# A change to a kernel

A Trainium2 kernel in raw Bass. Each change is traced through the code before it is run; then its result is given, and at the end why.

## The inputs

From the reference program:

~~~python
kernel_name = 'mk_decoder_preln_d1_seqx_r4_1d04b8'
~~~

The reference program's inputs, by name, type and shape:

~~~text
x: float32 [4, 512, 256]
ctx_512: float32 [4, 1024, 128]
L0_attn_in_proj_w: float32 [1024, 256]
L0_attn_conv_w: float32 [512, 1, 4]
L0_attn_conv_b: float32 [512]
L0_attn_x_proj_w: float32 [96, 512]
L0_attn_dt_proj_w: float32 [512, 64]
L0_attn_dt_proj_b: float32 [512]
L0_attn_A_log: float32 [512, 16]
L0_attn_D: float32 [512]
L0_attn_out_proj_w: float32 [256, 512]
L0_xattn_Wk: float32 [256, 256]
L0_xattn_bk: float32 [256]
L0_xattn_Wq: float32 [256, 256]
L0_xattn_bq: float32 [256]
L0_xattn_Wv: float32 [256, 256]
L0_xattn_bv: float32 [256]
L0_xattn_Wck: float32 [128, 256]
L0_xattn_bck: float32 [256]
L0_xattn_Wcq: float32 [256, 256]
L0_xattn_bcq: float32 [256]
L0_xattn_Wcv: float32 [128, 256]
L0_xattn_bcv: float32 [256]
L0_xattn_Wp: float32 [256, 256]
L0_xattn_bp: float32 [256]
L0_ffn_ln_gamma: float32 [256]
L0_ffn_ln_beta: float32 [256]
L0_ffn_abel_w: float32 [256, 256]
L0_ffn_abel_b: float32 [256]
L0_ffn_moe_gate_w: float32 [256, 8]
L0_ffn_moe_gate_b: float32 [8]
L0_ffn_ew1: float32 [8, 256, 512]
L0_ffn_eb1: float32 [8, 512]
L0_ffn_ew2: float32 [8, 512, 256]
L0_ffn_eb2: float32 [8, 256]
L0_ffn_gens: float32 [3, 256, 256]
L0_ffn_gc_w: float32 [512, 1]
L0_ffn_gc_b: float32 [1]
~~~

## The kernel

This version passes the check below. Parts that the changes do not touch are left out, as marked.

~~~python
import concourse.bass as bass
from concourse import mybir
from contextlib import ExitStack
from math import factorial
F32 = mybir.dt.float32
BF16 = mybir.dt.bfloat16
I32 = mybir.dt.int32
ALU = mybir.AluOpType
ACT = mybir.ActivationFunctionType
AXX = mybir.AxisListType.X
P = 128
NB, T, DM = 4, 512, 256
TC, CC = 1024, 128
TT = T // P
KM = DM // P
DI, NS, DCONV, RK = 512, 16, 4, 64
DT = DI // P
H, HD = 16, 16
HG = 4
NG = H // HG
VW = 32
SK = 6 * HD
SR = SK + 3
NPAR = 3
NPT = 9
NE, HID = 8, 512
HT = HID // P
NGEN, SQUARINGS = 3, 6
TOPK = 2
RT = 256
RS = RT // P
CAP = NB * T
NTILE = (TOPK * NB * T + NE * (RT - 1)) // RT
SPARE = NTILE - TOPK * NB * T // RT
ROWS = NE * CAP + SPARE * RT
EPS = 1e-5
# ... lines 37 to 45 stand in the diff
    kept_abel = nc.dram_tensor("kept_abel", (NB, T, DM), F32).ap()
    kept_sel = nc.dram_tensor("kept_sel", (NB, NE, T), F32).ap()
    kept_route = nc.dram_tensor("kept_route", (NB, P, 5 * TT), F32).ap()
    with ExitStack() as ctx:
        sems = []
        def sb(name, shape, dt=F32):
            return ctx.enter_context(nc.sbuf_tensor(name, shape, dt))
        def sem(name):
            s = ctx.enter_context(nc.semaphore(name))
            sems.append(s)
            return s
        PS = ctx.enter_context(nc.psum_tensor("PS", [P, 8, 512], F32))
        def bank(i):
            return PS[:, i, :]
        in_w = sb("in_w", [P, KM, 2 * DI])
        conv_w = sb("conv_w", [P, DT, DCONV])
        conv_b = sb("conv_b", [P, DT])
        xproj_w = sb("xproj_w", [P, DT, RK + 2 * NS])
        dt_w = sb("dt_w", [RK, DI])
        dt_b = sb("dt_b", [P, DT])
        A_neg = sb("A_neg", [P, DT, NS])
        D_skip = sb("D_skip", [P, DT])
        out_w = sb("out_w", [P, DT, DM])
        wq = sb("wq", [P, KM, DM])
        wk = sb("wk", [P, KM, DM])
        wv = sb("wv", [P, KM, DM])
        wcq = sb("wcq", [P, KM, DM])
        wck = sb("wck", [P, DM])
        wcv = sb("wcv", [P, DM])
        bqk = sb("bqk", [P, 4, KM])
        bv = sb("bv", [P, DM])
        bcv = sb("bcv", [P, DM])
        wp = sb("wp", [P, NG, DM])
        bp = sb("bp", [P, DM])
        gam = sb("gam", [P, KM])
        bet = sb("bet", [P, KM])
        abw = sb("abw", [P, KM, DM + NE])
        abb = sb("abb", [P, DM + NE])
        eb1 = sb("eb1", [P, NE, HT])
        eb2 = sb("eb2", [NE, DM])
        gcw = sb("gcw", [P, 2 * DM])
        gcb = sb("gcb", [P, 1])
        Wrot = sb("Wrot", [P, KM, DM])
        ident = sb("ident", [P, P])
        identb = sb("identb", [P, P], BF16)
        mask_qk = sb("mask_qk", [P, P], BF16)
        mask_kq = sb("mask_kq", [P, P], BF16)
        den_sel = sb("den_sel", [P, P])
        bc_sel = sb("bc_sel", [6 * NS, NS, P], BF16)
        eps_t = sb("eps_t", [P, 1])
        before = sb("before", [P, P], BF16)
        ones = sb("ones", [P, P], BF16)
        nil = sb("nil", [P, DM])
        base = sb("base", [P, NE])
        x_sb = sb("x_sb", [P, TT, DM])
        x1 = sb("x1", [P, TT, DM])
        xn = sb("xn", [P, TT, DM])
        xT = sb("xT", [P, KM, T])
        ctxT = sb("ctxT", [P, TC])
        stats = sb("stats", [P, TT, 6])
        mv = sb("mv", [P, TT, 2])
        rs = sb("rs", [P, 4, TT])
# ... lines 108 to 114 stand in the diff
        mrest = sb("mrest", [HG, T])
        m8 = sb("m8", [P, TT, 8])
        sel = sb("sel", [P, TT, NE])
        sel_ex = sb("sel_ex", [P, TT, NE])
        sel_e2 = sb("sel_e2", [P, TT, 1])
        s_gt = sb("s_gt", [P, TT, NE])
        s_eq = sb("s_eq", [P, TT, NE])
        s_one = sb("s_one", [P, TT, 1])
        s_zero = sb("s_zero", [P, NE])
        s_den = sb("s_den", [P, TT, 1])
        selT = sb("selT", [NE, T])
        gate = sb("gate", [P, 3, TT])
        maskb = sb("maskb", [P, TT, NE], BF16)
        s_pos = sb("s_pos", [P, TT, NE])
        s_nth = sb("s_nth", [P, TT, NE])
        route = sb("route", [P, 5, TT])
        row_f = sb("row_f", [P, TOPK, TT])
        fstats = sb("fstats", [P, TT, 6])
        fmv = sb("fmv", [P, TT, 2])
        fvar = sb("fvar", [P, 2, TT])
        froot = sb("froot", [P, 2, 3, TT])
        table_at = sb("table_at", [P, 1])
        NAR = 29696
        arena = sb("arena", [P, NAR])
        used = [0]
        def ar(n, dt=F32):
            words = n if dt == F32 else n // 2
            v = arena[:, used[0]:used[0] + words]
            used[0] += words
            assert used[0] <= NAR, used[0]
            return v if dt == F32 else v.bitcast(dt)
        def ar_start(at=0):
            used[0] = at
# ... lines 148 to 167 left out
        def chain(eng, s):
            count = [0]
            def link(ins):
                count[0] += 1
                ins.then_inc(s, 1)
                eng.wait_ge(s, count[0])
            link.sem, link.count = s, count
            return link
        ar_start()
        A_raw = ar(DT * NS).rearrange("p (k n) -> p k n", k=DT)
# ... lines 178 to 187 left out
        LATER = [
# ... lines 189 to 199 left out
            (bv[:], w["bv"].partition_broadcast(P)),
            (bcv[:], w["bcv"].partition_broadcast(P)),
            (bp[:], w["bp"].partition_broadcast(P)),
# ... lines 203 to 206 left out
            (abb[:, 0:DM], w["abel_b"].partition_broadcast(P)),
            (abb[:, DM:DM + NE], w["moe_gate_b"].partition_broadcast(P)),
            (eb1[:], w["eb1"]),
            (eb2[:], w["eb2"]),
            (gcw[:], w["gc_w"].rearrange("n o -> (n o)").partition_broadcast(P)),
            (gcb[:], w["gc_b"].partition_broadcast(P)),
        ]
        def constants(pool):
# ... lines 215 to 218 left out
            for part in range(3):
                link(nc.gpsimd.affine_select(out=bc_sel[:], in_=bc_sel[:], compare_op=ALU.not_equal, fill=1.0,
                                             base=-2 * NS * part - NS, pattern=[[-1, NS], [0, P]], channel_multiplier=1))
# ... lines 222 to 226 left out
                                         pattern=[[-1, P]], channel_multiplier=1))
            link(nc.gpsimd.affine_select(out=mask_kq[:], in_=mask_kq[:], compare_op=ALU.is_ge, fill=MASKED, base=0,
                                         pattern=[[1, P]], channel_multiplier=-1))
            link(nc.gpsimd.memset(den_sel[:], 0.0))
            v = den_sel[:].rearrange("p (a c) -> p a c", c=32)
            link(nc.gpsimd.affine_select(out=v, in_=v, compare_op=ALU.not_equal, fill=1.0, base=-HD,
                                         pattern=[[-32, 4], [0, 32]], channel_multiplier=1))
            nc.gpsimd.memset(eps_t[:], EPS).then_inc(const_ready, 1)
            for e in range(NE):
                nc.gpsimd.memset(base[:, e:e + 1], float(e * CAP))
            nc.gpsimd.memset(before[:], 0.0).then_inc(route_const, 1)
            nc.gpsimd.memset(ones[:], 1.0).then_inc(route_const, 1)
            pool.wait_ge(route_const, 2)
            nc.gpsimd.affine_select(out=before[:], in_=ones[:], compare_op=ALU.is_ge, fill=0.0, base=-1,
                                    pattern=[[1, P]], channel_multiplier=-1).then_inc(route_const, 1)
        with nc.Block() as block:
            @block.sync
            def _(sp):
                sp.dma_start(x_sb[:], x_in[0].rearrange("(t p) n -> p t n", p=P)).then_inc(x_loaded, 16)
                sp.dma_start(A_raw, w["A_log"].rearrange("(k p) n -> p k n", p=P)).then_inc(load_a, 16)
                for o, i in FIRST:
                    sp.dma_start(o, i).then_inc(load_w, 16)
            @block.gpsimd
            def _(pool):
                nc.gpsimd.memset(ident[:], 0.0).then_inc(id_ready, 1)
                pool.wait_ge(id_ready, 1)
                nc.gpsimd.affine_select(out=ident[:], in_=ident[:], compare_op=ALU.not_equal, fill=1.0, base=0,
                                        pattern=[[-1, P]], channel_multiplier=1).then_inc(id_ready, 1)
            @block.scalar
            def _(act):
                act.wait_ge(load_a, 16)
                nc.scalar.activation(A_neg[:], A_raw, ACT.Exp).then_inc(a_ready, 1)
                act.wait_ge(a_ready, 1)
# ... lines 260 to 266 stand in the diff
            stored dve_chain1 fxn_ready fxT_mm fxT_ready res_read fchain kept route_ready mask_ready rank_mm
            back rest_back tables numbered moved rows_mm rowsT_ready eo_ready summed diffed act_chain1
            dve_chain2 dve_chain3 act_chain3 pool_chain4 dve_chain4 den_ready""".split()
        S = {n: sem(n) for n in names}
        parts_stored = [sem(f"parts_stored{i}") for i in range(NPT)]
        brow_in = [sem(f"brow_in{j}") for j in range(4)]
        stack_in = [sem(f"stack_in{g}") for g in range(NG)]
        max_rows = [[sem(f"max_rows{g}_{side}") for side in ("context", "causal")] for g in range(NG)]
        weights_in = [sem(f"weights_in{i}") for i in range(3)]
        rows_back = [sem(f"rows_back{i}") for i in range(4)]
        eo_stored = [sem(f"eo_stored{i}") for i in range(3)]
        picked_in = [sem(f"picked_in{i}") for i in range(8)]
        def four(n=T):
            return ar(DT * n).rearrange("p (k n) -> p k n", k=DT)
        def stack(n):
            return ar(HG * n, BF16).rearrange("p (h n) -> p h n", h=HG)
        ar_start()
        delta, u, xs, zs = four(), four(), four(), four()
        scan_at = used[0]
        ar_start(scan_at + NS * T)
        xp, xc, tmp = four(T + 4), four(), four()
        ar_start(scan_at)
        Brow = ar(NS * T).rearrange("p (n t) -> p n t", n=NS)
        half = lambda: ar(2 * T).rearrange("p (k n) -> p k n", k=2)
        b_sb = [half(), half()]
        g_sb = [half(), half()]
# ... lines 293 to 298 stand in the diff
        pt = [ar(3 * T, BF16).rearrange("p (k n) -> p k n", k=3) for _ in range(4)]
        pre_at = used[0]
        V = ar(TT * H * VW).rearrange("p (t h d) -> p t h d", t=TT, h=H)
        VC = ar(2 * TT * H * VW).rearrange("p (t h d) -> p t h d", t=2 * TT, h=H)
        KC = [stack(TC) for _ in range(NPAR)]
        NPR = 8
        probs_at = used[0]
        probs = [ar(T) for _ in range(NPR)]
        ar_start(probs_at)
        pt += [ar(3 * T, BF16).rearrange("p (k n) -> p k n", k=3) for _ in range(NPT - 4)]
        ar_start()
        Q = [stack(T) for _ in range(NPAR)]
        K = [stack(T) for _ in range(NPAR)]
        C = [stack(T) for _ in range(NPAR)]
        YT = [ar(T) for _ in range(NG)]
        yt_end = used[0]
        Y1, Y2, R1, R2 = ar(T), ar(T), ar(T), ar(T)
        assert used[0] <= pre_at
        ar_start(scan_at + NS * T + DT * (3 * T + 4))
        ab = ar(TT * (DM + NE)).rearrange("p (t n) -> p t n", t=TT)
        xnF = ar(TT * DM).rearrange("p (t n) -> p t n", t=TT)
        xn2 = ar(TT * DM).rearrange("p (t n) -> p t n", t=TT)
        xTF = ar(KM * T).rearrange("p (k n) -> p k n", k=KM)
        dots = ar(DM)
        NWB, NXB = 3, 4
        ar_start()
        ew1 = [ar(KM * HID).rearrange("p (k n) -> p k n", k=KM) for _ in range(NWB)]
        ew2 = [ar(HT * DM).rearrange("p (k n) -> p k n", k=HT) for _ in range(NWB)]
        rows = [ar(RS * DM).rearrange("p (r n) -> p r n", r=RS) for _ in range(NXB)]
        rowsT = [ar(KM * RT).rearrange("p (k n) -> p k n", k=KM) for _ in range(2)]
        hid = [ar(HT * RT).rearrange("p (k n) -> p k n", k=HT) for _ in range(2)]
        eo = [ar(RS * DM).rearrange("p (r n) -> p r n", r=RS) for _ in range(3)]
        NGB = 8
# ... lines 332 to 395 left out
                                               ident[:])
                    if t == TT - 1:
                        last.then_inc(S["xT_mm"], 1)
        def load_stack(sp, g, i):
            x, dst, parts, n = ((2, C, Q_PART, T), (3, KC, K_PART, TC), (0, Q, Q_PART, T), (1, K, K_PART, T))[i]
            heads = slice(g * HG, (g + 1) * HG)
            for j, part in enumerate(parts):
                sp.dma_start(dst[g % NPAR][j * HD:(j + 1) * HD],
                             qkv_dram[x, part, heads, :, 0:n].rearrange("h d t -> d h t"))\
                    .then_inc(stack_in[g], 16)
        def load_stacks(sp, g):
            for i in range(4):
                load_stack(sp, g, i)
        def tok(t):
            return slice(t * P, (t + 1) * P)
        for b in range(NB + 1):
            begins, ends = b < NB, b >= 1
            with nc.Block() as block:
                @block.sync
                def _(sp):
                    def keep(dst, src):
                        sp.dma_start(dst, src).then_inc(S["kept"], 16)
                    if b == 0:
                        sp.dma_start(ctxT[:], ctx_t[0]).then_inc(ctx_loaded, 16)
                        for o, i in LATER:
                            sp.dma_start(o, i).then_inc(load_later, 16)
                    if begins:
                        sp.wait_ge(S["b_src_ready"], 1)
                        if ends:
                            sp.wait_ge(S["wp_mm"], TT)
                        sp.dma_start(b_rows, b_src[:]).then_inc(S["b_stored"], 16)
                        sp.wait_ge(S["b_stored"], 16)
# ... lines 428 to 433 stand in the diff
                        sp.wait_ge(S["abel_ready"], 1)
                        keep(kept_abel[b - 1].rearrange("(t p) n -> p t n", p=P), ab[:, :, 0:DM])
                        sp.wait_ge(S["res_added"], 2)
                        keep(kept_res[b - 1].rearrange("(t p) n -> p t n", p=P), x1[:])
                        sp.wait_ge(S["route_ready"], TT + 2)
                        keep(kept_route[b - 1], route[:].rearrange("p f t -> p (f t)"))
                        if not begins:
                            sp.wait_ge(S["kept"], 4 * 16)
                @block.gpsimd
                def _(pool):
                    if b == 0:
                        constants(pool)
                    if ends:
                        pool.wait_ge(S["fxn_ready"], TT)
                        nc.gpsimd.tensor_tensor(x1[:], x1[:], xnF, ALU.add).then_inc(S["res_added"], 1)
                        pool.wait_ge(S["fxn_ready"], 2 * TT)
                        pool.wait_ge(S["route_ready"], 1)
                        for t in range(TT):
                            for j in range(TOPK):
                                nc.gpsimd.indirect_dma_start(
                                    rows_in, bass.IndirectOffsetOnAxis(ap=route[:, j, t:t + 1].bitcast(I32), axis=0),
                                    xn2[:, t, :], None).then_inc(rows_stored, 16)
                        pool.wait_ge(S["res_added"], 1)
                        pool.wait_ge(S["abel_ready"], 1)
                        nc.gpsimd.tensor_tensor(x1[:], x1[:], ab[:, :, 0:DM], ALU.add).then_inc(S["res_added"], 1)
                        pool.wait_ge(rows_stored, 16 * TOPK * TT * b)
                @block.tensor
                def _(pe):
                    def project():
                        for t in range(TT):
                            o = bank(5 + t % 3)[:, (t // 3) * DM:(t // 3 + 1) * DM]
                            if t == 3:
# ... lines 466 to 516 left out
                    if begins:
                        pe.wait_ge(S["xp_ready"], DT)
                        for k in range(DT):
                            pe.wait_ge(S["xs_ready"], k + 1)
                            last = mm(bank(0)[0:RK + 2 * NS], xproj_w[:, k, :], xs[:, k, :], k == 0, k == DT - 1)
                        last.then_inc(S["xdbl_mm"], 1)
                        pe.wait_ge(S["dtin_ready"], 1)
                        for m in range(DT):
                            pe.wait_ge(S["z_ready"], m + 1)
                            mm(bank(1 + m), dt_w[:, m * P:(m + 1) * P], dtin[:], True, True).then_inc(S["dt_mm"], 1)
                    if ends:
                        abel()
                        count()
                @block.scalar
                def _(act):
                    link = chain(act, S["act_chain1"])
                    def columns():
                        act.wait_ge(S["fxT_mm"], 2)
                        nc.scalar.activation(xTF[:, 0, :], bank(5), ACT.Identity, bias=bet[:, 0:1], scale=gam[:, 0:1])\
                            .then_inc(S["fxT_ready"], 1)
                    if begins:
                        act.wait_ge(S["xT_mm"], 2)
                        nc.scalar.activation(xT[:, 0, :], bank(0), ACT.Copy).then_inc(S["xT_ready"], 1)
                        for m in range(DT):
                            act.wait_ge(S["inproj_mm"], m + 1)
                            nc.scalar.activation(xp[:, m, 3:3 + T], bank((2 + m) % 5), ACT.Copy).then_inc(S["xp_ready"], 1)
                        for m in range(DT):
                            act.wait_ge(S["xc_ready"], m + 1)
                            nc.scalar.activation(xs[:, m, :], xc[:, m, :], ACT.Silu).then_inc(S["xs_ready"], 1)
                            act.wait_ge(S["inproj_mm"], DT + m + 1)
                            nc.scalar.activation(zs[:, m, :], bank((6 + m) % 5), ACT.Silu).then_inc(S["z_ready"], 1)
                        if b == 0:
                            act.wait_ge(load_w, 16 * len(FIRST))
                        nc.scalar.activation(table_at[:], dt_b[:, 0:1], ACT.Exp)
                    if ends:
                        columns()
# ... lines 553 to 559 stand in the diff
                            nc.scalar.activation(tmp[:, m, :], bank(1 + m), ACT.Abs, bias=dt_b[:, m:m + 1])\
                                .then_inc(S["abs_done"], 1)
                            act.wait_ge(S["abs_done"], m + 1)
                            ins = nc.scalar.activation(tmp[:, m, :], tmp[:, m, :], ACT.Exp, scale=-1.0)
                        link(ins)
                        for m in range(DT):
                            nc.scalar.activation(tmp[:, m, :], tmp[:, m, :], ACT.Ln, bias=1.0).then_inc(S["sp_ready"], 1)
                    if ends:
                        act.wait_ge(S["sel_d"], 2)
                        nc.scalar.activation(sel_ex[:], sel_ex[:], ACT.Exp).then_inc(S["sel_e"], 1)
                        nc.scalar.activation(sel_e2[:], sel_e2[:], ACT.Exp).then_inc(S["sel_e"], 1)
                        act.wait_ge(S["abel_pre"], TT)
                        nc.scalar.activation(ab[:, :, 0:DM], ab[:, :, 0:DM], ACT.Gelu).then_inc(S["abel_ready"], 1)
                    if begins:
                        link(nc.scalar.activation(table_at[:], dt_b[:, 0:1], ACT.Exp))
                @block.vector
                def _(dve):
                    link = chain(dve, S["dve_chain1"])
                    fed = chain(dve, S["fchain"])
                    def residual():
                        for t in range(TT):
                            dve.wait_ge(S["wp_mm"], t + 1)
                            o = bank(5 + t % 3)[:, (t // 3) * DM:(t // 3 + 1) * DM]
                            nc.vector.tensor_tensor(x1[:, t, :], x1[:, t, :], o, ALU.add).then_inc(S["res_read"], 1)
                            dve.wait_ge(S["res_read"], t + 1)
                            ins = nc.vector.bn_stats(out=fstats[:, t, :], in_=x1[:, t, :])
                            if t < TT - 1:
                                ins.then_inc(fed.sem, 1)
                                fed.count[0] += 1
                        fed(ins)
                    def norm_first():
                        for t in range(TT):
# ... lines 592 to 635 left out
                    def over(v):
                        return v.to_broadcast([P, TT, NE])
# ... lines 638 to 654 left out
                    def place():
# ... lines 656 to 662 left out
                        fed(nc.vector.tensor_tensor(s_pos[:], counted[:, 0:TT, :],
                                                    base[:].unsqueeze(1).to_broadcast([P, TT, NE]), ALU.add))
# ... lines 665 to 692 left out
                    def split():
                        dve.wait_ge(S["bc_hi"], 1)
                        link(nc.vector.tensor_tensor(bcr[:, 0, :], bank(0)[RK:RK + 2 * NS], bc3[0:2 * NS], ALU.subtract))
                        nc.vector.tensor_copy(bc3[2 * NS:4 * NS], bcr[:, 0, :]).then_inc(S["bc3_ready"], 1)
                        mid = bcr[:, 1, :].bitcast(BF16)[:, 0:T]
                        link(nc.vector.tensor_copy(mid, bcr[:, 0, :]))
                        nc.vector.tensor_tensor(bc3[4 * NS:6 * NS], bcr[:, 0, :], mid, ALU.subtract)\
# ... lines 700 to 718 left out
                    if begins:
                        dve.wait_ge(S["xT_mm"], 2)
                        nc.vector.tensor_copy(xT[:, 1, :], bank(1)).then_inc(S["xT_ready"], 1)
                    if ends:
                        norm_first()
                    if begins:
                        conv(0)
                        conv(1)
                    if ends:
                        norm_second()
                    if begins:
                        conv(2)
                        conv(3)
                    if ends:
                        columns()
                    if begins:
                        split()
                        steps_of_time()
                    if ends:
                        logits()
                        choose()
                    if begins:
                        inputs()
                    if ends:
                        place()
                        weigh()
            if not begins:
                break
            UNITS = [(kh, n) for kh in range(DT // 2) for n in range(NS)]
            LAST = 23 if b == 0 else 24
            POW_AT = 2
            def power_out(s):
# ... lines 751 to 756 stand in the diff
                @block.sync
                def _(sp):
                    if b < NGEN:
                        sp.dma_start(GX, w["gens"][b].rearrange("(k p) n -> p k n", p=P)).then_inc(S["gen_in"], 16)
                    if b == 0:
                        sp.wait_ge(const_ready, 2)
                        n = 0
                        for g in range(NG):
                            for j in range(HG):
                                r = (g * HG + j) * HD
                                sp.dma_start(wp[32 * j:32 * j + HD, g, :], w["Wp"][r:r + HD, :]).then_inc(load_later, 16)
                                n += 16
                        sp.wait_ge(nil_ready, 1)
                        for r in range(0, ROWS, NE * P):
                            m = min(NE, (ROWS - r) // P)
                            sp.dma_start(rows_in[r:r + m * P, :].rearrange("(p r) n -> p r n", p=P),
                                         nil[:].unsqueeze(1).to_broadcast([P, m, DM])).then_inc(rows_clear, 16)
                        sp.wait_ge(load_later, n + 16 * len(LATER))
                        sp.wait_ge(rows_clear, 16 * -(-ROWS // (NE * P)))
                    else:
                        sp.wait_ge(S["kept"], 4 * 16)
                @block.tensor
                def _(pe):
                    o3 = bank(7).rearrange("p (k n) -> p k n", k=KM)
                    def turned(src):
                        for m in range(KM):
                            for k in range(KM):
                                last = nc.tensor.transpose(o3[:, m, k * P:(k + 1) * P], src[:, k, m * P:(m + 1) * P],
                                                           ident[:])
                        return last
                    def product(l, r, start=True):
                        for m in range(KM):
# ... lines 789 to 794 left out
                    def add_unit(c, stop):
                        for m in range(KM):
                            last = mm(o3[:, m, m * P:(m + 1) * P], ident[:], cI[c], False, stop and m == KM - 1)
                        return last
                    def power(s):
                        pe.wait_ge(S["pow_ev"], 1 + powers_out(s))
                        if s in (0, 3):
                            last = turned(GA if s == 0 else GA3)
                        elif s in (1, 2):
                            last = product(GT, GA if s == 1 else GA2)
                        elif s == 4:
                            add(12, GA3, True)
                            add(11, GA2)
                        elif s == 5:
                            add(10, GA)
                            last = add_unit(9, True)
                        elif s in (6, 8, 10):
                            c = 3 * (10 - s) // 2
                            add(c + 2, GA2, True)
                            add(c + 1, GA)
                        elif s in (7, 9, 11):
                            add_unit(3 * (11 - s) // 2, False)
                            last = product(GT, GX, False)
                        elif s < 23:
                            last = turned(GX) if s % 2 == 0 else product(GT, GX)
                        elif s == 23:
                            last = product(GX, GT) if b == 0 else product(GT, GX)
                        else:
                            last = product(GX, Wrot) if b < NGEN - 1 else product(Wrot, GX)
                        if power_out(s):
                            last.then_inc(S["pow_mm"], 1)
                    def row(n, to, done):
# ... lines 827 to 835 stand in the diff
                            last = mm(bank(4 + k), ident[:], g_sb[i % 2][:, k, :], n == 0, n == NS - 1)
                        last.then_inc(S["y_mm"], 1)
                        if b < NGEN and 0 <= i - POW_AT <= LAST:
                            power(i - POW_AT)
                @block.scalar
                def _(act):
                    def power_read(s):
                        act.wait_ge(S["pow_mm"], powers_out(s + 1))
                        dst = {0: GT, 1: GA2, 2: GA3, 3: GT, 24: Wrot[:]}.get(s)
                        if dst is None:
                            dst = Wrot[:] if s == 23 and b == 0 else GT if s > 11 and s % 2 == 0 else GX
                        nc.scalar.activation(dst.rearrange("p k n -> p (k n)"), bank(7), ACT.Copy)\
                            .then_inc(S["pow_ev"], 1)
                    for i, (kh, n) in enumerate(UNITS):
                        if i >= 2:
                            act.wait_ge(S["h_done"], i - 1)
                        else:
                            act.wait_ge(S["dve_chain2"], 1)
                        for k in range(2):
                            last = nc.scalar.activation(decay(i)[:, k, 1:T], delta[:, 2 * kh + k, 1:T], ACT.Exp,
                                                        scale=A_neg[:, 2 * kh + k, n:n + 1])
                        last.then_inc(S["a_done"], 1)
                        if b < NGEN:
                            if i == 1:
                                act.wait_ge(S["gen_in"], 16)
                                nc.scalar.activation(GA, GX, ACT.Copy, scale=2.0 ** -SQUARINGS).then_inc(S["pow_ev"], 1)
                            if 2 <= i <= 4:
                                for c in range(i - 2, 13, 3):
                                    nc.scalar.activation(cI[c], ident[:], ACT.Copy, scale=coef[c])
                            if power_out(i - POW_AT - 3) and i >= POW_AT + 3:
                                power_read(i - POW_AT - 3)
                @block.gpsimd
                def _(pool):
                    for i, (kh, n) in enumerate(UNITS):
                        if kh == 0 and n % 4 == 0:
                            pool.wait_ge(brow_in[n // 4], 16)
                        if i >= 2:
                            pool.wait_ge(S["h_done"], i - 1)
# ... lines 874 to 879 stand in the diff
                    flat = "p k n -> p (k n)"
                    def gate_channels(kh):
                        dve.wait_ge(S["y_mm"], NS * (kh + 1))
                        for k in range(2 * kh, 2 * kh + 2):
                            nc.vector.scalar_tensor_tensor(delta[:, k, :], xs[:, k, :], D_skip[:, k:k + 1],
                                                           bank(4 + k % 2), ALU.mult, ALU.add).then_inc(S["y_read"], 1)
                            dve.wait_ge(S["y_read"], k + 1)
                            nc.vector.tensor_tensor(u[:, k, :], delta[:, k, :], zs[:, k, :], ALU.mult)\
                                .then_inc(S["gated"], 1)
                    link(nc.vector.memset(PS[:, 0:4, 0:1], 0.0))
# ... lines 890 to 907 stand in the diff
            LOAD_AFTER = {1: ((0,), 2), 2: ((1,), 3), 3: ((2,), 0), 5: ((3, 4), 1)}
            with nc.Block() as block:
                @block.sync
                def _(sp):
                    for i, (x, hh, half) in enumerate(TILES):
                        sp.wait_ge(S["parts_ready"], i + 1)
                        dst = qkv_dram[x, :, 8 * hh:8 * hh + 8, :, half * T:(half + 1) * T]
                        sp.dma_start(dst.rearrange("j h d t -> (h d) j t"), pt[i % NPT]).then_inc(parts_stored[i % NPT], 16)
                        if i == 1:
                            sp.wait_ge(S["outproj_mm"], TT)
                        if i in LOAD_AFTER:
                            tiles, operand = LOAD_AFTER[i]
                            for tile in tiles:
                                sp.wait_ge(parts_stored[tile], 16)
                            load_stack(sp, 0, operand)
                @block.tensor
                def _(pe):
                    pe.wait_ge(S["gated"], DT)
                    for t in range(TT):
                        for k in range(DT):
                            last = mm(bank(4 + t)[:, 0:DM], u[:, k, tok(t)], out_w[:, k, :], k == 0, k == DT - 1)
                        last.then_inc(S["outproj_mm"], 1)
                    to_columns(pe, xn, TT, 0)
                    pe.wait_ge(S["xT_ready"], 4)
                    pe.wait_ge(ctx_loaded, 16 * (b + 1))
                    ws = [wq, wk, wcq]
                    nv = [0]
                    def value_tile():
                        t = nv[0]
                        if t >= 2:
                            pe.wait_ge(S["v_ready"], t - 1)
                        o = bank(t % 2)[:, 0:DM]
# ... lines 940 to 944 left out
                        last.then_inc(S["v_mm"], 1)
                        nv[0] += 1
                    for i, (x, hh, half) in enumerate(TILES):
                        if i >= 6:
                            pe.wait_ge(S["hi_f_ready"], i - 5)
# ... lines 950 to 954 left out
                        else:
                            last = mm(o, wck[:, cols], ctxT[:, half * T:(half + 1) * T], True, True)
                        last.then_inc(S["qkv_mm"], 1)
# ... lines 958 to 961 left out
                def _(act):
                    link = chain(act, S["act_chain3"])
                    act.wait_ge(S["xT_mm"], 4)
                    nc.scalar.activation(xT[:, 0, :], bank(0), ACT.Copy).then_inc(S["xT_ready"], 1)
                    for i, (x, hh, half) in enumerate(TILES):
                        act.wait_ge(S["qkv_mm"], i + 1)
                        if i >= NPT:
                            act.wait_ge(parts_stored[i % NPT], 16)
                        if i >= 2:
                            act.wait_ge(S["mid_ready"], i - 1)
                        bias = bqk[:, x, hh:hh + 1]
                        nc.scalar.activation(pt[i % NPT][:, 0, :], bank(2 + i % 6), ACT.Identity, bias=bias)
                        nc.scalar.activation(f_sb[i % 2], bank(2 + i % 6), ACT.Identity, bias=bias)\
                            .then_inc(S["hi_f_ready"], 1)
                @block.gpsimd
                def _(pool):
# ... lines 978 to 983 left out
                    nc.gpsimd.tensor_tensor(x1[:], x1[:], bp[:].unsqueeze(1).to_broadcast([P, TT, DM]), ALU.add)\
                        .then_inc(S["bp_added"], 1)
                    for i in range(len(TILES)):
                        pool.wait_ge(S["mid_ready"], i + 1)
                        nc.gpsimd.tensor_tensor(pt[i % NPT][:, 2, :], r_sb[i % 2], pt[i % NPT][:, 1, :], ALU.subtract)\
                            .then_inc(S["parts_ready"], 1)
                @block.vector
                def _(dve):
                    link = chain(dve, S["dve_chain3"])
                    def residual(t):
                        dve.wait_ge(S["outproj_mm"], t + 1)
# ... lines 995 to 1000 left out
                    def value_tile():
                        t = nv[0]
                        dve.wait_ge(S["v_mm"], t + 1)
# ... lines 1004 to 1008 left out
                    for i in range(len(TILES)):
                        dve.wait_ge(S["hi_f_ready"], i + 1)
                        if i >= 2:
                            dve.wait_ge(S["parts_ready"], i - 1)
                        link(nc.vector.tensor_tensor(r_sb[i % 2], f_sb[i % 2], pt[i % NPT][:, 0, :], ALU.subtract))
                        nc.vector.tensor_copy(pt[i % NPT][:, 1, :], r_sb[i % 2]).then_inc(S["mid_ready"], 1)
# ... lines 1015 to 1027 left out
            def all_stored(eng, bufs=range(NPT)):
                for i in bufs:
                    eng.wait_ge(parts_stored[i], 16 * len(range(i, len(TILES), NPT)))
            with nc.Block() as block:
# ... lines 1032 to 1175 left out
                def _(act):
                    def copy_sums(g):
# ... lines 1178 to 1180 left out
                        nc.scalar.activation(Y1, bank(6), ACT.Copy)
                        nc.scalar.activation(Y2, bank(7), ACT.Copy).then_inc(S["pv_copied"], 1)
                    def copy_denominators(g):
                        for i in range(2):
                            n = ring_den(g, i)
                            act.wait_ge(S["ring_mm"], n + 1)
                            nc.scalar.activation(den_sb[:, i, :], bank(4 + n % 2), ACT.Copy)\
# ... lines 1188 to 1256 left out
        with nc.Block() as block:
            @block.sync
            def _(sp):
# ... lines 1260 to 1269 left out
                def row(i):
                    return sp.value_load(where[0:1, 1, i:i + 1].bitcast(I32), min_val=0, max_val=ROWS - RT)
                def rows_load(i):
                    if i >= NXB:
                        sp.wait_ge(S["rows_mm"], i - NXB + 1)
                    sp.dma_start(rows[i % NXB], rows_in[bass.ds(row(i), RT), :].rearrange("(r p) n -> p r n", p=P))\
# ... lines 1276 to 1393 left out
            def _(act):
# ... lines 1395 to 1410 left out
                for q in range(NQ):
# ... lines 1412 to 1414 left out
                    nc.scalar.activation(moeT[q % 2].rearrange("p k n -> p (k n)"), bank(2 + q % 2)[:, 0:KM * P],
                                         ACT.Copy).then_inc(S["moeT_ready"], 1)
# ... lines 1417 to 1420 left out
            def _(dve):
# ... lines 1422 to 1440 left out
                link(nc.vector.tensor_tensor(ended, number.unsqueeze(2).to_broadcast(wide),
                                             tiles_end.unsqueeze(1).to_broadcast(wide), ALU.is_ge))
                link(nc.vector.reduce_sum(expert, ended, AXX))
                link(nc.vector.tensor_tensor(at_end, ended, tiles_of.unsqueeze(1).to_broadcast(wide), ALU.mult))
# ... lines 1445 to 1459 left out
                for e in range(NE):
                    link(nc.vector.tensor_scalar(gone, expert, float(e), None, ALU.is_equal))
                    link(nc.vector.tensor_tensor(eb1_part if e else eb1_of,
                                                 gone.unsqueeze(2).to_broadcast([P, NTILE, HT]),
                                                 eb1[:, e, :].unsqueeze(1).to_broadcast([P, NTILE, HT]), ALU.mult))
# ... lines 1465 to 1504 left out
                def gated(q):
# ... lines 1506 to 1525 left out
                for q in range(NQ):
                    summed(q)
                    if q >= 3:
                        gated(q - 3)
# ... lines 1530 to 1533 left out
                for q in range(NQ - 3, NQ):
                    gated(q)
                gate_in(NB - 1)
                mixed(NB - 1)
def kernel(**inputs):
# ... lines 1539 to 1560 left out
    for name, a in arrays.items():
        a = np.ascontiguousarray(a)
        feed[f"in_{name}"] = a
        aps[name] = nc.dram_tensor(f"in_{name}", a.shape, mybir.dt.from_np(a.dtype), kind="ExternalInput").ap()
    out = nc.dram_tensor("out", (NB, T, DM), F32, kind="ExternalOutput").ap()
# ... lines 1566 to 1568 left out
~~~

## The check

Each version is built for the chip and then run in the instruction-level simulator with its race detector on. The run must end, and the outputs must be finite and agree with the reference within bounds. A version can fail by a data race, a semaphore race, a deadlock, NaN or inf, wrong values, a read of memory that it has not written, or a refusal by the build. The simulator fills memory that was never written with NaN and refuses most reads of bytes that still belong to an earlier tile.

## Change 1, to the kernel above

~~~diff
--- before.py
+++ after.py
@@ -37,9 +37,10 @@
 MASKED = -1e30
 Q_PART = [0, 0, 0, 1, 1, 2]
 K_PART = [0, 1, 2, 0, 1, 0]
+POOL_C = range(5, 14, 4)
 def decoder(nc, w, x_in, ctx_t, out):
     qkv_dram = nc.dram_tensor("stack_parts", (4, 3, H, HD, TC), BF16).ap()
-    b_rows = nc.dram_tensor("b_rows", (NS, T), F32).ap()
+    b_rows = nc.dram_tensor("b_rows", (2 * NS, T), F32).ap()
     rows_in = nc.dram_tensor("rows_in", (ROWS, DM), F32).ap()
     rows_out = nc.dram_tensor("rows_out", (NTILE * RT, DM), F32).ap()
     kept_res = nc.dram_tensor("kept_res", (NB, T, DM), F32).ap()
@@ -108,7 +109,7 @@
         dtin = sb("dtin", [RK, T])
         bc3 = sb("bc3", [6 * NS, T], BF16)
         bcr = sb("bcr", [2 * NS, 2, T])
-        b_src = sb("b_src", [NS, T])
+        b_src = sb("b_src", [2 * NS, T])
         maxs = sb("maxs", [P, 2, TT, 2 * HG])
         mparts = sb("mparts", [HG, 2, 3, T], BF16)
         den_sb = xn[:].rearrange("p (a t) n -> p a (t n)", a=2)
@@ -260,7 +261,7 @@
                 nc.scalar.activation(A_neg[:], A_neg[:], ACT.Copy, scale=-1.0).then_inc(a_ready, 1)
         names = """xn_ready xT_mm xT_ready inproj_mm xp_ready xc_ready xs_ready z_ready xdbl_mm dtin_ready bc_hi
             bc3_ready dt_mm abs_done sp_ready cn_mm gen_in pow_mm pow_ev b_src_ready b_stored b_ready a_done
-            h_done g_done y_mm y_read gated outproj_mm bp_added qkv_mm hi_f_ready mid_ready parts_ready v_mm
+            h_done g_done g_pool crow_in y_mm y_read gated outproj_mm bp_added qkv_mm hi_f_ready mid_ready parts_ready v_mm
             v_init v_ready ones_ready max_mm max_done mt_mm mt_read mparts_ready ring_mm ring_read pv_mm
             pv_copied norm_ready y_ready wp_mm res_added hid_mm hid_ready eo_mm ab_mm abel_pre abel_ready
             sel_d sel_e sel_ready wT_mm wT_ready eb_mm moeT_mm moeT_ready rot_mm gate_z gate_e out_ready
@@ -293,6 +294,9 @@
         h_sb = [half(), half()]
         GA, GT, GA2, GA3, GX = (ar(KM * DM).rearrange("p (k n) -> p k n", k=KM) for _ in range(5))
         cI = [ar(P) for _ in range(13)]
+        ar_start(NAR - len(POOL_C) * T - 2 * T)
+        h_sb.append(half())
+        Crow = ar(len(POOL_C) * T).rearrange("p (n t) -> p n t", n=len(POOL_C))
         ar_start(scan_at)
         f_sb = [ar(T), ar(T)]
         r_sb = [ar(T), ar(T)]
@@ -428,6 +432,8 @@
                         for j in range(4):
                             sp.dma_start(Brow[:, 4 * j:4 * j + 4, :], b_rows[4 * j:4 * j + 4, :].partition_broadcast(P))\
                                 .then_inc(brow_in[j], 16)
+                        sp.dma_start(Crow, b_rows[NS + POOL_C.start:NS + POOL_C.stop:POOL_C.step, :]
+                                     .partition_broadcast(P)).then_inc(S["crow_in"], 16)
                     if ends:
                         sp.wait_ge(S["wT_ready"], 1)
                         keep(kept_sel[b - 1], selT[:])
@@ -553,7 +559,7 @@
                     if begins:
                         act.wait_ge(S["xdbl_mm"], 1)
                         nc.scalar.activation(dtin[:], bank(0)[0:RK], ACT.Copy).then_inc(S["dtin_ready"], 1)
-                        nc.scalar.activation(b_src[:], bank(0)[RK:RK + NS], ACT.Copy).then_inc(S["b_src_ready"], 1)
+                        nc.scalar.activation(b_src[:], bank(0)[RK:RK + 2 * NS], ACT.Copy).then_inc(S["b_src_ready"], 1)
                         nc.scalar.activation(bc3[0:2 * NS], bank(0)[RK:RK + 2 * NS], ACT.Copy).then_inc(S["bc_hi"], 1)
                         for m in range(DT):
                             act.wait_ge(S["dt_mm"], m + 1)
@@ -751,6 +757,17 @@
                 return s <= LAST and s not in (4, 6, 8, 10)
             def powers_out(s):
                 return sum(power_out(i) for i in range(s))
+            def pooled(n):
+                return n in POOL_C
+            def by_vector(i):
+                return sum(not pooled(n) for _, n in UNITS[:i])
+            def by_pool(i):
+                return sum(pooled(n) for _, n in UNITS[:i])
+            def product_done(eng, i):
+                if pooled(UNITS[i][1]):
+                    eng.wait_ge(S["g_pool"], by_pool(i + 1))
+                else:
+                    eng.wait_ge(S["g_done"], by_vector(i + 1))
             def decay(i):
                 return PS[:, 2 * (i % 2):2 * (i % 2) + 2, :]
             with nc.Block() as block:
@@ -827,9 +844,11 @@
                         mm(bank(to), bc_sel[:, n, :], bc3[:], True, True).then_inc(S[done], 1)
                     row(0, 6, "cn_mm")
                     for i, (kh, n) in enumerate(UNITS):
-                        pe.wait_ge(S["g_done"], i + 1)
-                        if i + 1 < len(UNITS):
-                            row(UNITS[i + 1][1], 6, "cn_mm")
+                        product_done(pe, i)
+                        for later in range(i + 1, min(i + 3, len(UNITS))):
+                            if not pooled(UNITS[i][1]) and not pooled(UNITS[later][1]):
+                                row(UNITS[later][1], 6, "cn_mm")
+                                break
                         if n == 0 and kh >= 1:
                             pe.wait_ge(S["y_read"], 2 * kh)
                         for k in range(2):
@@ -874,6 +893,15 @@
                         nc.gpsimd.tensor_tensor(b_sb[i % 2], u[:, 2 * kh:2 * kh + 2, :],
                                                 Brow[:, n, :].unsqueeze(1).to_broadcast([P, 2, T]),
                                                 ALU.mult).then_inc(S["b_ready"], 1)
+                        if i >= 2 and pooled(UNITS[i - 2][1]):
+                            g = i - 2
+                            c = POOL_C.index(UNITS[g][1])
+                            if by_pool(g) == 0:
+                                pool.wait_ge(S["crow_in"], 16)
+                            pool.wait_ge(S["y_mm"], g - 1)
+                            nc.gpsimd.tensor_tensor(g_sb[g % 2], h_sb[g % 3],
+                                                    Crow[:, c, :].unsqueeze(1).to_broadcast([P, 2, T]),
+                                                    ALU.mult).then_inc(S["g_pool"], 1)
                 @block.vector
                 def _(dve):
                     link = chain(dve, S["dve_chain2"])
@@ -890,18 +918,20 @@
                     for i, (kh, n) in enumerate(UNITS):
                         dve.wait_ge(S["b_ready"], i + 1)
                         dve.wait_ge(S["a_done"], i + 1)
-                        if i >= 2:
-                            dve.wait_ge(S["g_done"], i - 1)
-                        nc.vector.tensor_tensor_scan(h_sb[i % 2].rearrange(flat), decay(i).rearrange(flat),
+                        if i >= 3:
+                            product_done(dve, i - 3)
+                        nc.vector.tensor_tensor_scan(h_sb[i % 3].rearrange(flat), decay(i).rearrange(flat),
                                                      b_sb[i % 2].rearrange(flat), 0.0, ALU.mult, ALU.add)\
                             .then_inc(S["h_done"], 1)
                         if kh >= 1 and n == 0:
                             gate_channels(kh - 1)
+                        if pooled(n):
+                            continue
                         dve.wait_ge(S["h_done"], i + 1)
-                        dve.wait_ge(S["cn_mm"], i + 1)
+                        dve.wait_ge(S["cn_mm"], by_vector(i + 1))
                         if i >= 2:
                             dve.wait_ge(S["y_mm"], i - 1)
-                        nc.vector.tensor_tensor(g_sb[i % 2], h_sb[i % 2], bank(6).unsqueeze(1).to_broadcast([P, 2, T]),
+                        nc.vector.tensor_tensor(g_sb[i % 2], h_sb[i % 3], bank(6).unsqueeze(1).to_broadcast([P, 2, T]),
                                                 ALU.mult).then_inc(S["g_done"], 1)
                     gate_channels(DT // 2 - 1)
             TILES = [(x, hh, half) for hh in range(2) for x, half in ((0, 0), (1, 0), (2, 0), (3, 0), (3, 1))]
~~~

### Trace

1. The hunks in diff order.
- `POOL_C = range(5, 14, 4)`, which is 5, 9, 13. `b_rows` grows to (2*NS, T).
- `b_src` grows to [2*NS, T].
- Semaphores `g_pool` and `crow_in` join `names`.
- The arena gains a third `h_sb` and `Crow`, placed at its end.
- SP gains one DMA into `Crow` after the four `Brow` DMAs.
- ScalarE copies 32 partitions of bank 0 into `b_src`.
- Helpers `pooled`, `by_vector`, `by_pool`, `product_done` appear.
- TensorE waits by `product_done`, and the `row` calls that write bank 6 skip pooled units.
- GpSimd gains the product h*C for pooled units, two trips late.
- VectorE rotates `h_sb` over three, skips pooled products and counts `cn_mm` by `by_vector`.

2. Does the new arena space fit, and is it free? `scan_at` is 4*2048 = 8192 words. `Brow` ends at 16384, `b_sb` at 18432, `g_sb` at 20480, the two `h_sb` at 22528, the five `GA`..`GX` at 25088, and `cI` (13*128) at 26752. The new start is 29696 - 1536 - 1024 = 27136. `h_sb[2]` runs to 28160 and `Crow` to 29696, exactly `NAR`, so the assert holds. `half` is still the lambda there. Inside the scan block nothing printed overlaps.

3. `Crow` is filled during the first block, so its tenants there matter. `xp`, `xc`, `tmp` end at 16384 + 6160 = 22544. `ab` ends at 23600, `xnF` at 24624, `xn2` at 25648, `xTF` at 26672, `dots` at 26928. That is below 27136. Lines 332 to 395 may allocate more, but they are left out.

4. Could `Crow` land on live attention data when b >= 1? From `pre_at` = 13312, V, VC and KC end at 25600, so `probs` covers 25600 to 29696. The attention block is over by then, and SP also passes `sp.wait_ge(S["wp_mm"], TT)` before it stores `b_rows`, which comes before the new DMA. The projection follows the products that read `probs` on TensorE, whose matmuls complete in program order by the Trainium skill's TensorE page. On the other side, `pt[4..8]` (25600 to 29440) is written in the block after the scan. The chain there is `g_pool` to `y_mm` to `gated` to `outproj_mm` to `xT_mm`, and only then ScalarE. Closed.

5. Who writes the C rows? The projection puts dt in rows 0 to 63, B in 64 to 79 and C in 80 to 95 of bank 0. The copy `b_src[:], bank(0)[RK:RK + 2 * NS]` starts at partition 64 and fills all 32 rows, so no unwritten row is stored. The DMA `b_rows, b_src[:]` has equal shapes, and `sp.wait_ge(S["b_stored"], 16)` precedes the reads, the full count the Trainium skill's DMA page asks for. The slice is 21:30:4, giving 21, 25, 29, that is C rows 5, 9, 13. By Python slicing that is three rows, matching `Crow` [P, 3, T]. No other stepped slice is printed, so builder support for it is a small residual risk. In the next batch, the store to `b_rows` comes after GpSimd passed `crow_in`.

6. GpSimd trips. The pooled units are i = 5, 9, 13, 21, 25, 29. Unit 5 is handled at trip 7: `pool.wait_ge(S["h_done"], i - 1)` is 6, so scan 5 has landed. `by_pool(5)` is 0, so `crow_in` is waited for 16. `y_mm` >= 4 means units 0 to 3 have been accumulated, which frees `g_sb[1]` from unit 3. Unit 21 at trip 23 waits for `h_done` 22 and `y_mm` 20. Unit 29 falls at trip 31, the last, so none is dropped. All operands are in SBUF, legal for GpSimd. Its neighbour writes `b_sb`, which this product does not read, so no cross-core dependency arises between consecutive Pool instructions.

7. Can VectorE overwrite an h still being read? Scan 8 writes `h_sb[2]`, which unit 5 holds. It first runs `product_done(dve, 5)`, which is `g_pool` >= `by_pool(6)` = 1. Scan 3 waits for `g_done` >= `by_vector(1)` = 1. Scan 31 writes `h_sb[1]` after `product_done` of unit 28: `by_vector(29)` = 29 - 5 = 24, as 5, 9, 13, 21, 25 are pooled. Closed.

8. `g_sb` between engines: VectorE's unit 7 writes `g_sb[1]` after `y_mm` >= 6, so unit 5's matmuls have read it. Unit 6 writes `g_sb[0]` after `y_mm` >= 5, which covers unit 4. GpSimd's unit 9 waits for `y_mm` >= 8, covering unit 7. All ordered.

9. Bank 6 and `cn_mm`. `row(0)` gives 1. Trips 0 to 3 request units 1 to 4, giving 5. Trip 4 skips pooled 5 and requests 6, giving 6; trip 5 requests nothing; trip 6 requests 7, giving 7. VectorE at unit 6 waits for `by_vector(7)` = 6, and at unit 7 for `by_vector(8)` = 7. Trip 28 requests 30, trip 29 none, trip 30 requests 31, for a total of 26 = `by_vector(32)`. Each overwrite follows `g_done` of the last reader: at trip 4 it is `g_done` >= 5. No read of bank 6 overlaps its write, and no count is met early.

10. Does `continue` weaken `h_done`? At unit 5 VectorE issues no self-wait, and scan 6 follows. Both increments come from one queue, which the Trainium skill calls strict FIFO. Scan 6 reads `b_sb[0]` and writes `h_sb[0]`, neither touched by scan 5. ScalarE's decay at trip 7 waits for `h_done` 6 before reusing the banks of scan 5.

11. Deadlock around a pooled unit? TensorE trip 5 needs `g_pool` 1, from GpSimd trip 7, which needs scan 5 and `y_mm` 4. VectorE's unit 6 needs `cn_mm` 6, issued at TensorE trip 4, and `y_mm` 5, so it does not wait for GpSimd's product. VectorE's unit 7 waits for row 7 from trip 6, after unit 5. GpSimd's product 5 waits on nothing from VectorE's unit 7. No cycle.

12. The power chain on bank 7: TensorE trip p runs `power(p - 2)`, needing ScalarE's read at trip p + 2, which needs `h_done` >= p + 1 and `pow_mm` from TensorE trip p - 1 (`power_read(p - 3)`). When p is pooled, scan p is already done. ScalarE trip i otherwise needs TensorE trip i - 3; if that unit is pooled, GpSimd trip i - 1 supplies it, needing `h_done` >= i - 2, whose scans have earlier decays. No cycle.

13. The half boundary: at i = 16 VectorE scans, then `gate_channels(0)` waits for `y_mm` 16. Unit 13's product comes at GpSimd trip 15 with `h_done` 14, well before. The gate overwrites `u[:, 0:2]` and `delta[:, 0:2]`; their readers finished by `b_ready` 17 and `a_done` 17, and the delayed product reads neither. Closed.

14. Do the new semaphores restart each batch? The waits for `g_pool` and `crow_in` assume zero, as those for `h_done` and `brow_in` do. Both are members of `S`, but the clearing lines are left out. Every increment of either is consumed by a wait before the scan block ends.

15. No fault was found on the printed lines. The riskiest new access is the reuse of `h_sb[2]` by scan 8 while GpSimd reads unit 5's state; `product_done(dve, i - 3)` closes it. What remains is the stepped slice at build time and arena uses or clears in omitted lines. The forecast is a pass.

Verdict before the run: it passes the check (chance of passing: 88 in 100).

### Result

The version passed the check. It also gave the right result on a Trainium2 chip.

## Why change 1 passed

A near version failed with a data race:

~~~text
RaceCondition: Single-core race (core 0)
WRITE(arena) without proper synchronization with prior op READ(arena) that updates kept to 32, but this WRITE only waited on kept >= 0 since its last clear or decrement (128 increments before that are not counted). The prior op is SDMA packets on HWDGE queue of SP (qSPDynamicHW) engines 0,1,2,3,4,5,6,7,8,9,10,11,12,13,14,15 (#500 on engine 0).
[cut]
~~~

From that version to this one:

~~~diff
--- before.py
+++ after.py
@@ -292,7 +292,9 @@
         b_sb = [half(), half()]
         g_sb = [half(), half()]
-        h_sb = [half(), half(), half()]
+        h_sb = [half(), half()]
         GA, GT, GA2, GA3, GX = (ar(KM * DM).rearrange("p (k n) -> p k n", k=KM) for _ in range(5))
         cI = [ar(P) for _ in range(13)]
+        ar_start(NAR - len(POOL_C) * T - 2 * T)
+        h_sb.append(half())
         Crow = ar(len(POOL_C) * T).rearrange("p (n t) -> p n t", n=len(POOL_C))
         ar_start(scan_at)
~~~

The easiest place to break was where the third `h_sb` buffer sits. `ar_start(NAR - len(POOL_C) * T - 2 * T)` puts it at words 27136 to 28160, above `dots`, which ends at 26928.

In the near version `h_sb = [half(), half(), half()]` puts it at 22528 to 23552, over `ab` at 22544 to 23600. SP's `keep(kept_abel...)` reads `ab` and is the second DMA on `kept`, which is the message's 32. SP alone waits for all four, with `sp.wait_ge(S["kept"], 4 * 16)`. VectorE never does.

The WRITE is likely scan 2 in batch b = 3. The 128 uncounted increments equal two batches of 64. For b = 1 and 2, `act.wait_ge(S["gen_in"], 16)` precedes decay 2, so scan 2 follows a later SP DMA. The Trainium skill's DMA page says that when a later descriptor on an engine's queue completes, the earlier one has finished reading. At b = 3, `if b < NGEN` removes that DMA.

The same guard covers `GA`, which still lies over `ab` in the passing version but is written only for b < NGEN. The deciding rule, from the message, is that an engine's write must be ordered after an SP DMA's read by a wait.

The trace in hindsight. The forecast was right. Steps 2 and 3 decided it: 27136 lies above 26928, which is what separates the versions. The trace never considered the `kept_abel` DMA still reading `ab` when scans begin, and never asked whether `GA` at 22528 to 23040 may overwrite it. Step 15 ranked scan 8's reuse of `h_sb[2]` as riskiest; the near run points to placement instead. Step 3 left lines 332 to 395 open and step 14 the clearing lines. The pass settles the stepped slice at build time and found no race there in the simulator, and the chip run gave the right result.

To carry over. When a buffer is added to an arena shared between blocks, compare its range with every earlier tenant that a DMA may still be reading, and find the wait on the writing engine in each batch, including those where a conditional DMA is skipped.
